# A change to a kernel

A Trainium2 kernel in raw Bass. Each change is traced through the code before it is run; then its result is given, and at the end why.

## The inputs

From the reference program:

~~~python
kernel_name = 'mk_xattn_ffn_d4_seqx_r8_99d41a'
~~~

The reference program's inputs, by name, type and shape:

~~~text
x: float32 [64, 64, 128]
ctx_1024: float32 [64, 64, 128]
mask_BxS2_bk0: bool [64, 64]
L0_xattn_Wq: float32 [128, 8]
L0_xattn_bq: float32 [8]
L0_xattn_Wout: float32 [128, 128]
L0_xattn_bout: float32 [128]
L0_ffn_Wr: float32 [128, 8]
L0_ffn_W1: float32 [8, 128, 512]
L0_ffn_W2: float32 [8, 512, 128]
L1_xattn_ifgate_w: float32 [16, 384]
L1_xattn_ifgate_b: float32 [16]
L1_xattn_outnorm_w: float32 [128]
L1_ffn_router_w: float32 [8, 128]
L1_ffn_router_b: float32 [8]
L1_ffn_lang_w: float32 [4, 128]
L1_ffn_lang_b: float32 [4]
L1_ffn_w1: float32 [8, 128, 512]
L1_ffn_b1: float32 [8, 512]
L1_ffn_w2: float32 [8, 512, 128]
L1_ffn_b2: float32 [8, 128]
L2_xattn_Wq: float32 [128, 128]
L2_xattn_bq: float32 [128]
L2_xattn_Wk: float32 [128, 128]
L2_xattn_bk: float32 [128]
L2_xattn_Wv: float32 [128, 128]
L2_xattn_bv: float32 [128]
L2_xattn_Wo: float32 [128, 128]
L2_xattn_bo: float32 [128]
L2_ffn_gate_w: float32 [16, 128]
L2_ffn_Wg: float32 [16, 512, 128]
L2_ffn_Wu: float32 [16, 512, 128]
L2_ffn_Wd: float32 [16, 128, 512]
L2_ffn_Sg: float32 [256, 128]
L2_ffn_Su: float32 [256, 128]
L2_ffn_Sd: float32 [128, 256]
L3_xattn_q_w: float32 [128, 128]
L3_xattn_q_b: float32 [128]
L3_xattn_kv_w: float32 [128, 256]
L3_xattn_kv_b: float32 [256]
L3_xattn_proj_w: float32 [128, 128]
L3_xattn_proj_b: float32 [128]
L3_ffn_rw1: float32 [128, 512]
L3_ffn_rb1: float32 [512]
L3_ffn_rw2: float32 [512, 8]
L3_ffn_rb2: float32 [8]
L3_ffn_W1: float32 [8, 128, 512]
L3_ffn_b1: float32 [8, 512]
L3_ffn_W2: float32 [8, 512, 128]
L3_ffn_b2: float32 [8, 128]
~~~

## The kernel

This version passes the check below. Parts that the changes do not touch are left out, as marked.

~~~python
from contextlib import ExitStack
import concourse.bass as bass
from concourse import mybir
STAGES = 8
ALU = mybir.AluOpType
ACT = mybir.ActivationFunctionType
F32 = mybir.dt.float32
I32 = mybir.dt.int32
U8 = mybir.dt.uint8
BF16 = mybir.dt.bfloat16
AX = mybir.AxisListType
P = 128
B, S, D = 64, 64, 128
T = B * S
NT = T // P
CH = 512
NC = T // CH
TPC = CH // P
FF = 512
HS = FF // P
LN_EPS = 1e-5
# ... lines 22 to 28 stand in the diff
class Kernel:
    def __init__(self, nc, ctx, dram):
        self.nc, self.ctx, self.dram, self.sems, self.old_sems = nc, ctx, dram, [], []
        self.x = self.sb("x", [P, NT, D])
        self.xn_rows = self.sb("xn", [P, NT, GROW])
        self.xn = self.xn_rows[:, :, 0:D]
        self.xnT = self.sb("xnT", [P, T])
        self.stats = self.sb("stats", [P, NT, 6])
        self.ctxT = self.sb("ctxT", [P, T])
        self.ident = self.sb("ident", [P, P])
        self.spare = self.sb("spare", [1, 1])
        self.ones = self.sb("ones", [P, P])
        self.psum = ctx.enter_context(nc.psum_tensor("psum", [P, 8 * CH], F32))
        self.bank = [self.psum[:, i * CH:(i + 1) * CH] for i in range(8)]
    def sb(self, name, shape, dt=F32):
        return self.ctx.enter_context(self.nc.sbuf_tensor(name, shape, dt))
    def sem(self, name):
        self.sems.append(self.nc.alloc_semaphore(name=name))
        return self.sems[-1]
    def end_stage(self):
        self.old_sems, self.sems = self.sems, []
# ... lines 50 to 52 left out
    def load_root_table(self):
        self.nc.scalar.activation(self.spare[:], self.zeros[0:1, 0:1], ACT.Sqrt)
    def scratch(self, name, shape):
        return self.nc.dram_tensor(name, shape, F32, kind="Internal").ap()
class Steps:
    def __init__(self, eng, sem):
        self.eng, self.sem, self.n = eng, sem, 0
# ... lines 60 to 63 left out
def flat(ap):
    return ap.rearrange("p a b -> p (a b)")
def tile_stats(k, j):
    return k.nc.vector.bn_stats(k.stats[:, j, :], k.x[:, j, :])
def load_inputs(k):
# ... lines 69 to 72 left out
    k.zeros = k.sb("zeros", [P, XROW])
    tables, attention_tables = make_tables(k), make_attention_tables(k)
    rows = k.dram["x"].rearrange("b s d -> (b s) d").rearrange("(j p) d -> p j d", p=P)
# ... lines 76 to 115 left out
class Weights:
# ... lines 117 to 120 left out
    def sb(self, name, shape, dt=F32):
        return self.st.enter_context(self.k.nc.sbuf_tensor(f"{self.tag}_{name}", shape, dt))
# ... lines 123 to 151 left out
class MlstmWeights(Weights):
# ... lines 153 to 155 left out
        self.w, self.bias = self.sb("w", [P, 2, 3, 32]), self.sb("bias", [P, 2])
# ... lines 157 to 161 left out
    def fetch(self, sp):
# ... lines 163 to 165 left out
        for q in range(2):
            sp.dma_start(self.w[:, q, :, 0:8], dram["ifgate_wT"].rearrange("(i d) g -> d i g", i=3)[:, :, q * 8:(q + 1) * 8]).then_inc(self.loaded, 16)
            rows = dram["L1_xattn_ifgate_b"][q * 8:(q + 1) * 8].rearrange("(d o) -> d o", o=1)
# ... lines 169 to 194 left out
        self.bias = self.sb("bias", [P, D])
        self.wv_turned, self.wvo, self.bv_rows = self.sb("wv_turned", [P, D]), self.sb("wvo", [P, D]), self.sb("bv_rows", [P, P])
        self.row_f, self.row = self.sb("row_f", [2, P]), self.sb("row", [2, P], BF16)
# ... lines 198 to 207 left out
class ContextOfMasked:
# ... lines 209 to 243 left out
    def project_value(self, pe, c):
# ... lines 245 to 247 left out
        for t in range(TPC):
            at = (c * TPC + t) * P
# ... lines 250 to 290 left out
class ChoiceWeights(Weights):
    TOTAL, NX, W, SS = 64, 16, 32, 2
# ... lines 293 to 356 left out
        zeros = self.k.zeros[:, 0:self.w.VB].rearrange("p (o c w) -> p o c w", o=1, w=self.w.VW)
# ... lines 358 to 395 left out
def layer_norm(k, n, w):
# ... lines 397 to 402 left out
    with ExitStack() as st:
# ... lines 404 to 409 left out
        with nc.Block() as block:
            @block.vector
            def _(dve):
                s = k.stats
                TT, TS, STT = nc.vector.tensor_tensor, nc.vector.tensor_scalar, nc.vector.scalar_tensor_tensor
# ... lines 415 to 434 left out
                def copy(g):
                    dve.wait_ge(turned, g + 1)
                    nc.vector.tensor_copy(k.xnT[:, g * CH:(g + 1) * CH], k.bank[g][:]).then_inc(copied["dve"], 1)
# ... lines 438 to 468 left out
            def _(act):
# ... lines 470 to 472 left out
                def copy(g):
                    act.wait_ge(turned, g + 1)
                    nc.scalar.copy(k.xnT[:, g * CH:(g + 1) * CH], k.bank[g][:]).then_inc(copied["act"], 1)
# ... lines 476 to 484 left out
def autocorrelation_attention(k, weights):
    nc = k.nc
    DH, TOP, W = 8, 11, 32
    ROW = T // 4
    HALF = ROW // 2
    BC = B // 4
    with ExitStack() as st:
        def sb(name, shape, dt=F32):
            return st.enter_context(nc.sbuf_tensor(f"a0_{name}", shape, dt))
        def sem(name):
            return k.sem(f"a0_{name}")
# ... lines 496 to 514 left out
        with nc.Block() as block:
# ... lines 516 to 537 left out
            def _(pe):
                pe.wait_ge(wl, weights.TOTAL)
                pe.wait_ge(k.ctx_loaded, 16)
                for i, src in enumerate((k.xnT, k.ctxT)):
                    for r in range(2):
                        for c in range(4):
                            at = c * ROW + r * HALF
# ... lines 545 to 548 left out
                for n in range(BC):
                    ns = slice(n * S, (n + 1) * S)
                    for c in range(4):
                        rows = slice(c * W, (c + 1) * W)
                        nc.tensor.matmul(k.bank[4 + c][0:S, 0:S], qk[rows, 1, ns], qk[rows, 0, ns], start=n == 0, stop=n == BC - 1)
                    for c in range(4):
                        rows = slice(c * W, (c + 1) * W)
# ... lines 556 to 597 left out
            def _(dve):
# ... lines 599 to 622 left out
                for g in range(NC):
                    dve.wait_ge(om, g + 1)
                    xs = flat(k.x[:, g * TPC:(g + 1) * TPC, :])
# ... lines 626 to 629 left out
def wait(eng, sem, value):
    if not isinstance(value, int) or value > 0:
        eng.wait_ge(sem, value)
# ... lines 633 to 636 left out
def make_tables(k):
# ... lines 638 to 648 left out
    def fill(pool):
# ... lines 650 to 669 left out
        while w < NT:
            pool.wait_ge(made, n)
            nc.gpsimd.tensor_scalar(k.tokval[:, w:2 * w], k.tokval[:, 0:w], float(2 ** w), None, ALU.mult).then_inc(made, 1)
            n, w = n + 1, 2 * w
    return fill
def bc(ap, shape, axis):
    names = list("abcd"[:len(ap.shape)])
    if axis == len(names):
        src = " ".join(names[:-1]) + f" ({names[-1]} o)"
    else:
        src = " ".join(names[:axis]) + f" (o {names[axis]}) " + " ".join(names[axis + 1:])
    out = names[:axis] + ["o"] + names[axis:]
    return ap.rearrange(f"{src} -> {' '.join(out)}", o=1).broadcast_to(shape)
class Moe:
    def __init__(self, k, tag, choices, w1, w2, act, b1=None, b1_rows=None, b2=None):
        self.k, self.tag, self.choices, self.act = k, tag, choices, act
        self.w1, self.w2, self.b1, self.b1_rows, self.b2 = w1, w2, b1, b1_rows, b2
        self.packed = choices * NT
        self.parts = self.packed + NE - 1
def route(k, st, m, weights, beside=None):
    nc, tag = k.nc, m.tag
    def sb(name, shape, dt=F32):
        return st.enter_context(nc.sbuf_tensor(f"{tag}_{name}", shape, dt))
    SH = (P, NT, NE)
    GR = 8
    N, W = m.parts, 32
    ROWS_OF = m.choices * NT
    SHIFT = 17 if m.choices == 2 else 18
    lg = m.lg
    m.cols = m.packed
# ... lines 700 to 706 stand in the diff
            return tmp.enter_context(nc.sbuf_tensor(f"{tag}_{name}", shape, dt))
        t1, t2, oh1, oh2, any_ = [tb(n, [P, NT, NE]) for n in ("t1", "t2", "oh1", "oh2", "any")]
        mx = tb("mx", [P, 4, NT])
        gate = tb("gate", [P, 2, NT])
        cnt, cum, exc, slotv = [tb(n, [P, NE, NT]) for n in ("cnt", "cum", "exc", "slotv")]
        small = tb("small", [P, 3, NE])
        smalli = tb("smalli", [P, 3, NE], I32)
        part_rows, part_cols = tb("part_rows", [P, 2, P]), tb("part_cols", [P, 2, P])
        begun, below = tb("begun", [P, 4, N]), tb("below", [P, N])
        tile_f, tile_no = tb("tile_f", [1, N]), tb("tile_no", [1, 2, N], I32)
        slot, sloti, sloti2 = tb("slot", [P, 2, NT]), tb("sloti", [P, 2, NT], I32), tb("sloti2", [P, 2, NT], I32)
# ... lines 718 to 723 left out
        ti, choice_i = [tb(n, [P, m.cols], I32) for n in ("ti", "choice_i")]
# ... lines 725 to 735 left out
        with nc.Block() as block:
# ... lines 737 to 743 left out
            def _(dve):
                step = Steps(dve, steps)
                TT, TS, RED = nc.vector.tensor_tensor, nc.vector.tensor_scalar, nc.vector.tensor_reduce
# ... lines 747 to 773 left out
                first, n_e, cut, off = exc[:, :, 0], small[:, 0], small[:, 1], small[:, 2]
                first_i, rest_i, tile_i = [smalli[:, i] for i in range(3)]
                def rows(block, lo=0):
# ... lines 777 to 788 left out
                STT = nc.vector.scalar_tensor_tensor
                TT(part_rows[:, 0].rearrange("p (b w) -> p b w", w=W)[:, :, 0:NE], bc(tile_i, (P, P // W, NE), 1),
                   bc(off, (P, P // W, NE), 1), ALU.add).then_inc(rows_made, 1)
                STT(out=rows(1, 1), in0=cut[:, 1:], scalar=float(P), in1=n_e[:, 0:NE - 1], op0=ALU.mult, op1=ALU.add).then_inc(rows_made, 1)
                STT(out=rows(2), in0=cut, scalar=float(P), in1=n_e, op0=ALU.mult, op1=ALU.add).then_inc(rows_made, 1)
                nc.vector.tensor_copy(rows(3), cut).then_inc(rows_made, 1)
                step(TT(slotv[:], k.bank[0][:, 0:NE * NT].rearrange("p (j e) -> p e j", e=NE), exc[:], ALU.add))
                for c, hot in enumerate((oh1, oh2)[:m.choices]):
                    step(TT(t1[:], hot[:], slotv[:].rearrange("p e j -> p j e"), ALU.mult))
                    step(RED(slot[:, c, :], t1[:], AX.X, ALU.add))
                n = m.choices
                step(nc.vector.tensor_copy(sloti[:, 0:n], slot[:, 0:n]))
# ... lines 801 to 806 left out
                late_step = Steps(dve, late)
                def begin_parts():
                    dve.wait_ge(rows_turned, 2)
                    late_step(nc.vector.tensor_copy(part_cols[:].rearrange("p a b -> p (a b)"), k.bank[7][:, 0:2 * P]))
                    TS(begun[:], k.part_no[:, :, 0:N], part_cols[:, 0, 0:1], None, ALU.is_ge).then_inc(parts_begun, 1)
                def finish_parts():
                    dve.wait_ge(parts_found, 1)
                    expert, upto, off_at, from_ = [k.bank[7][:, b * N:(b + 1) * N] for b in (0, 2, 3, 1)]
                    TT(m.mine[:], k.slot_at[:, 0:N], from_, ALU.is_ge).then_inc(late, 1)
                    TT(below[:], k.slot_at[:, 0:N], upto, ALU.is_lt).then_inc(late, 1)
                    TT(tile_f[:], k.iota_f[0:1, 0:N], off_at[0:1], ALU.subtract).then_inc(late, 1)
                    late_step.n += 3
                    dve.wait_ge(late, late_step.n)
                    TT(m.mine[:], m.mine[:], below[:], ALU.mult).then_inc(late, 1)
                    TS(tile_no[:, 0], tile_f[:], float(m.packed - 1), None, ALU.min).then_inc(late, 1)
# ... lines 822 to 829 stand in the diff
                    TT(picked[:, g % 2], col_of[:], bc(fii[:, js], (P, m.cols, GR), 1), ALU.is_equal).then_inc(tile_hot, 1)
                    TT(ohr[:, g % 2], row_of[:], bc(fri[:, js], (P, P, GR), 1), ALU.is_equal).then_inc(tile_hot, 1)
                    dve.wait_ge(tile_hot, 2 * g + 2)
                    TT(ohi[:, g % 2], picked[:, g % 2], bc(tokv[:, js], (P, m.cols, GR), 1), ALU.mult).then_inc(oh, 1)
                    if g == TURN:
                        begin_parts()
                    if g == FINISH:
                        finish_parts()
                if m.b1 is not None:
                    dve.wait_ge(b1_turned, 1)
                    late_step(nc.vector.tensor_copy(m.b1[:], k.bank[0][:, 0:NE * HS]))
                dve.wait_ge(one_used, NG)
                late_step(TS(ti[:], k.bank[1][:, 0:m.cols].bitcast(I32), SHIFT, None, ALU.arith_shift_right))
                TS(m.dst[:], ti[:], -float(CODE0 * ROWS_OF), None, ALU.add).then_inc(late, 1)
                late_step.n += 1
                if m.choices == 2:
                    late_step(TS(choice_i[:], ti[:], 1, None, ALU.bitwise_and))
                    TS(m.src[:], m.dst[:], 1, None, ALU.arith_shift_right)
                    TS(m.second[:], choice_i[:], 0.0, None, ALU.add)
            @block.gpsimd
            def _(pool):
# ... lines 851 to 855 left out
                nc.gpsimd.memset(part_rows[:, 1, 1:NE], float(FF)).then_inc(tables, 1)
                if beside is not None:
                    beside.pool(pool)
            @block.scalar
            def _(act):
# ... lines 861 to 866 left out
                if beside is not None:
                    beside.scalar_rest(act)
            @block.tensor
            def _(pe):
                if beside is not None:
                    beside.tensor_first(pe)
                pe.wait_ge(steps, count_any(m))
                nc.tensor.matmul(k.bank[0][:, 0:NE * NT], k.tri[:], flat(any_[:]), start=True, stop=True)
                nc.tensor.matmul(k.bank[0][:, NE * NT:], k.ones[:], flat(any_[:]), start=True, stop=True).then_inc(rk, 1)
                if beside is not None:
# ... lines 877 to 879 left out
                for i in range(2):
                    nc.tensor.transpose(k.bank[7][:, i * P:(i + 1) * P], part_rows[:, i, :], k.ident[:]).then_inc(rows_turned, 1)
                for g in range(NG):
                    pe.wait_ge(oh, g + 1)
                    for u in range(GR):
                        at = g * GR + u
                        last = nc.tensor.matmul(k.bank[1][:, 0:m.cols], ohr[:, g % 2, :, u], ohi[:, g % 2, :, u],
                                                start=at == 0, stop=at == NT * m.choices - 1)
                    last.then_inc(one_used, 1)
                    if g == TURN + 1:
                        pe.wait_ge(parts_begun, 1)
                        nc.tensor.matmul(k.bank[7][:, 0:4 * N], part_cols[:, 1, :], flat(begun[:]), start=True, stop=True).then_inc(parts_found, 1)
                    if g == NG - 2 and m.b1 is not None:
                        pe.wait_ge(wl, 16 * len(weights))
                        nc.tensor.transpose(k.bank[0][:, 0:NE * HS], m.b1_rows[:], k.ident[0:NE * HS, 0:NE * HS]).then_inc(b1_turned, 1)
def count_any(m):
    return 13
# ... lines 897 to 920 stand in the diff
        back = [k.sem(f"{tag}_y_back{q}") for q in range(PARTS)]
        second, whole, pool_added, stored = [k.sem(f"{tag}_{s}") for s in ("second_added", "first_added", "first_added_by_pool", "out_stored")]
        QUARTER = TP * m.choices * D
        results = [(m.w1, m.w2)[q // 2][:, q % 2 * QUARTER:(q % 2 + 1) * QUARTER].rearrange("p (j c d) -> p j c d", j=TP, c=m.choices)
# ... lines 925 to 937 stand in the diff
        def wait_whole(eng, q):
            eng.wait_ge((whole, pool_added)[q % 2], q // 2 + 1)
        with nc.Block() as block:
# ... lines 941 to 948 stand in the diff
                if out is not None:
                    for q in range(PARTS):
                        wait_whole(sp, q)
                        sp.dma_start(out[:, tiles(q), :], k.x[:, tiles(q), :]).then_inc(stored, 16)
                    sp.wait_ge(stored, 16 * PARTS)
            @block.gpsimd
# ... lines 955 to 973 stand in the diff
                        pool.wait_ge(second, q + 1)
                    add(nc.gpsimd, 0, q).then_inc(pool_added, 1)
# ... lines 976 to 1136 stand in the diff
                        tile_stats(k, q * TP + t)
                for q in range(PARTS):
                    if m.choices == 2:
                        add(nc.vector, 1, q).then_inc(second, 1)
                        dve.wait_ge(second, q + 1)
                    if q % 2 == 0:
                        add(nc.vector, 0, q).then_inc(whole, 1)
                    elif out is None and q == 1:
                        measure(0)
                if out is None:
                    for q in range(1, PARTS):
                        measure(q)
def token_logits(k, tag, lg, w, cols, loaded, total, bias=None):
    nc = k.nc
    W = 32
# ... lines 1152 to 1185 left out
def moe_top1(k, weights):
    nc = k.nc
    with ExitStack() as st:
        def sb(name, shape, dt=F32):
            return st.enter_context(nc.sbuf_tensor(name, shape, dt))
        w1, w2 = sb("f0_w1", [P, NE * FF]), sb("f0_w2", [P, NE * FF])
# ... lines 1192 to 1228 left out
def mlstm(k, weights):
    nc = k.nc
    NH, DH, CAP = 8, 16, 15.0
    G, W = NH // 2, 32
    HW = DH + 1
    VW = 2 * HW
    VB = G * VW
    ROW = T // 4
    HALF = ROW // 2
    with ExitStack() as st:
        def sb(name, shape, dt=F32):
            return st.enter_context(nc.sbuf_tensor(f"a1_{name}", shape, dt))
        def sem(name):
            return k.sem(f"a1_{name}")
        TT, TS, STT = nc.vector.tensor_tensor, nc.vector.tensor_scalar, nc.vector.scalar_tensor_tensor
        w, bias, gain, v2 = weights.w, weights.bias, weights.gain, weights.v2
# ... lines 1245 to 1247 left out
        rows4 = sb("rows", [P, 4, 2, HALF])
        pre_i, pre_f, lfc, top = [rows4[:, n] for n in range(4)]
        keep, cut = sb("keep", [P, HALF]), sb("cut", [P, HALF])
# ... lines 1251 to 1283 left out
        def within(m, n):
            return not isinstance(m, int) or m < n
# ... lines 1286 to 1291 left out
        def load_maxima(eng, p):
            for u in range(2):
                for b in range(2):
                    at = 4 * u + 2 * b + p
                    src = d_m.rearrange("(g p) (m u b t) -> p u b m g t", p=2, u=2, b=2, t=S)[p, u, b]
# ... lines 1297 to 1302 left out
        with nc.Block() as block:
# ... lines 1304 to 1318 left out
            def _(pool):
# ... lines 1320 to 1343 left out
                def body(m, u):
                    wait(pool, s_done, m - 1)
                    g.tensor_tensor(qs[u][:], k.xnT[:, bass.ds(m * P, P)], k.ones[:], ALU.mult)
                    g.tensor_tensor(km[u][:], bc(k.ctxT[:, bass.ds(m * P, P)].rearrange("d (b s) -> d b s", b=2), (P, 2, 2, S), 2),
                                    parity[:].rearrange("d (o h w) -> d o h w", o=1, w=1).broadcast_to((P, 2, 2, S)), ALU.mult).then_inc(km_ready, 1)
                    if reached(m, 3):
                        norm(m - 3, 1 - u)
# ... lines 1351 to 1353 left out
                for c in range(NT // 8):
                    js = slice(8 * c, 8 * c + 8)
                    pool.wait_ge(scaled, c + 1)
                    xs = flat(k.x[:, js, :])
                    g.tensor_tensor(xs, hg[:, js].rearrange("p j h d -> p (j h d)"), xs, ALU.add).then_inc(x_added, 1)
            @block.tensor
            def _(pe):
                pe.wait_ge(w_ready, 1)
                for q in (1, 0):
                    for i, src in enumerate((k.xnT, k.ctxT)):
                        for r in range(2):
                            for c in range(4):
                                at = c * ROW + r * HALF
# ... lines 1367 to 1385 left out
                def scores(m, u):
                    pe.wait_ge(km_ready, m + 1)
                    wait(pe, p_ready, m)
                    for b in range(2):
                        for g in range(G):
                            rows = slice(W * g, W * (g + 1))
# ... lines 1392 to 1404 left out
                def body(m, u):
                    if within(m, NT - 1):
                        scores(m + 1, 1 - u)
                    weigh(m, u)
                    if within(m, NT - 2):
                        decay(m + 2, u)
# ... lines 1411 to 1465 left out
                def body(m, u):
                    if within(m, NT - 1):
                        decay(m + 1, 1 - u)
                    evacuate(m, u)
# ... lines 1470 to 1521 left out
                def body(m, u):
                    if reached(m, 4):
                        square_sum(m - 4, u)
                    multiply(m, u)
                    if within(m, NT - 1):
                        shift(m + 1, 1 - u)
# ... lines 1528 to 1562 left out
        def sb(name, shape, dt=F32):
            return st.enter_context(nc.sbuf_tensor(f"f1_{name}", shape, dt))
        w1, w2 = sb("w1", [P, NE * FF]), sb("w2", [P, NE * FF])
        b1, b1_rows, b2 = sb("b1", [P, NE * HS]), sb("b1_rows", [NE * HS, P]), sb("b2", [P, NE * D])
# ... lines 1567 to 1607 left out
        def sb(name, shape, dt=F32):
            return st.enter_context(nc.sbuf_tensor(f"f3_{name}", shape, dt))
        w1, w2 = sb("w1", [P, NE * FF]), sb("w2", [P, NE * FF])
        b1, b1_rows, b2 = sb("b1", [P, NE * HS]), sb("b1_rows", [NE * HS, P]), sb("b2", [P, NE * D])
# ... lines 1612 to 1618 left out
        up, act_done, down, copied, turned = [k.sem("f3_router_" + s) for s in (
            "up_done", "relu_done", "second_done", "logits_copied", "logits_turned")]
# ... lines 1621 to 1677 left out
        def sb(name, shape, dt=F32):
            return st.enter_context(nc.sbuf_tensor(f"a2_{name}", shape, dt))
        def sem(name):
            return k.sem(f"a2_{name}")
# ... lines 1682 to 1686 left out
        dropped, zeroed, biased, q_done, q_out, s_done, maxed, shifted, expd, summed, inverted, turned, pT_ready, pv, added = [sem(n) for n in (
            "masks_made", "weights_zeroed", "x_biased", "q_done", "q_copied", "scores_done", "maximum_found", "scores_shifted", "exp_done",
            "sums_done", "sums_inverted", "weights_turned", "turned_copied", "pv_done", "x_added")]
# ... lines 1690 to 1823 left out
        def sb(name, shape, dt=F32):
            return st.enter_context(nc.sbuf_tensor(f"a3_{name}", shape, dt))
        def sem(name):
            return k.sem(f"a3_{name}")
# ... lines 1828 to 1831 left out
        row_f, row = sb("row_f", [2, P]), sb("row", [2, P], BF16)
        slot = sb("slot", [P, NS])
# ... lines 1834 to 1871 left out
                def body(m, u):
                    if isinstance(m, int):
                        pool.wait_ge(q_out, m // TPC + 1)
                    wait(pool, s_done, m - 1)
                    ts = bass.ds(m * P, P)
                    g.tensor_tensor(qr[u][:], qT[:, ts], k.ones[:], ALU.mult)
                    g.tensor_tensor(km[u][:], bc(kT[:, ts].rearrange("d (b s) -> d b s", b=2), (P, 2, NS, S), 2),
                                    slot[:].rearrange("d (o h w) -> d o h w", o=1, w=1).broadcast_to((P, 2, NS, S)), ALU.mult).then_inc(kq_ready, 1)
                    xs = flat(k.x[:])[:, bass.ds(m * D, D)]
                    g.tensor_tensor(xs, xs, pb[:], ALU.add).then_inc(x_biased, 1)
# ... lines 1882 to 1928 left out
                def body(m, u):
                    if not is_last(m):
                        scores(m + 1, 1 - u)
                    if not early(m, 2):
                        turn_heads(m - 2, u)
                    if not early(m, 1):
                        weigh(m - 1, 1 - u)
                    if not early(m, 2):
                        project_out(m - 2, u)
                    turn(m, u)
# ... lines 1939 to 1970 left out
                def body(m, u):
                    if not early(m, 2):
                        copy_heads(m - 2, u)
                    copy_turned(m, u)
                    if not is_last(m):
                        exp(m + 1, 1 - u)
# ... lines 1977 to 2017 left out
                def body(m, u):
                    if not is_last(m):
                        shift(m + 1, 1 - u)
                    if not early(m, 2):
                        add(m - 2)
                    if not early(m, 1):
                        divide(m - 1, 1 - u)
                    if not early(m, 2):
                        measure(m - 2)
# ... lines 2027 to 2046 left out
        def sb(name, shape, dt=F32):
            return st.enter_context(nc.sbuf_tensor(f"f2_{name}", shape, dt))
        def sem(name):
            return k.sem(f"f2_{name}")
        TT, TS, RED, CP = nc.vector.tensor_tensor, nc.vector.tensor_scalar, nc.vector.tensor_reduce, nc.vector.tensor_copy
# ... lines 2052 to 2076 left out
        slots = sb("slots", [P, HI, EG])
        bits = sb("bits", [P, EG, CT], I32)
        token = sb("token", [P, NX, CT], I32)
        xs = sb("xs", [P, 2, CT, XROW])
        kept = sb("kept", [P, 2, CT])
        xsT = sb("xsT", [P, 2, CAP])
# ... lines 2083 to 2093 left out
        gathered = [[sem(f"gathered{u}{t}") for t in range(CT)] for u in range(2)]
        scattered, loaded = sem("scattered"), [sem(f"w_loaded{u}") for u in range(2)]
        turned, xsT_ready, up, gelu, mul, down, y_ready, scores_kept = [sem(s) for s in (
            "x_turned", "x_copied", "up_done", "gelu_done", "multiplied", "down_done", "y_ready", "scores_kept")]
# ... lines 2098 to 2174 left out
                def gather(e):
                    if e % EG == 0:
                        pool.wait_ge(tokens_ready, e // EG + 1)
                    for t in range(CT):
                        nc.gpsimd.indirect_dma_start(xs[:, e % 2, t, :], None, k.d_xs,
                                                     bass.IndirectOffsetOnAxis(token[:, e, t:t + 1], 0)).then_inc(gathered[e % 2][t], 16)
# ... lines 2181 to 2288 left out
                def body(i, group=0, end=False):
                    for u in range(2):
                        e = 2 * i + u
                        ahead = (i + u, 1 - u)
                        more = not (end and u)
                        for s in range(1, HS - 1):
                            up_slice(i, u, s)
                        if more:
                            turn(*ahead)
                        up_slice(i, u, HS - 1)
                        if more:
                            up_slice(*ahead, 0)
                        if group and u == 0:
                            rank(group)
                        if group and u:
                            invert(group, 1)
                        pe.wait_ge(mul, HS * e + HS)
                        wait(pe, y_ready, e)
                        for t in range(CT):
                            for s in range(HS):
                                last = nc.tensor.matmul(k.bank[6][:, t * P:(t + 1) * P], h[:, s, t * P:(t + 1) * P], wd[:, u, s, :],
                                                        start=s == 0, stop=s == HS - 1)
                        last.then_inc(down, 1)
                        if group and u == 0:
                            invert(group, 0)
                    if group:
                        invert(group, 2)
                        invert(group, 3)
                        place(group)
# ... lines 2318 to 2350 left out
                def copy(i, u):
                    e = 2 * i + u
                    act.wait_ge(turned, e + 1)
                    wait(act, up, HS * (e - 1))
                    nc.scalar.copy(xsT[:, u, :], k.bank[0][:]).then_inc(xsT_ready, 1)
                def body(i, end=False):
                    for u in range(2):
                        e = 2 * i + u
                        for s in range(HS):
                            if s == HS - 1 and not (end and u):
                                copy(i + u, 1 - u)
                            act.wait_ge(up, HS * e + s + 1)
                            wait(act, mul, HS * e + s - 1)
                            nc.scalar.activation(g[:, s % 2, :], k.bank[1 + s % 2][:], ACT.Gelu).then_inc(gelu, 1)
# ... lines 2365 to 2562 left out
~~~

## The check

Each version is built for the chip and then run in the instruction-level simulator with its race detector on. The run must end, and the outputs must be finite and agree with the reference within bounds. A version can fail by a data race, a semaphore race, a deadlock, NaN or inf, wrong values, a read of memory that it has not written, or a refusal by the build. The simulator fills memory that was never written with NaN and refuses most reads of bytes that still belong to an earlier tile. The race detector takes semaphore waits and drains, with what follows from them, as order. Queue order serves between TensorE's matmuls and transposes, except in the row-tile case below; on another engine it does not order a compute instruction's write after an earlier compute instruction's read, whatever the distance. It also counts as data races, when nothing orders them, two engines on one PSUM bank and 32-partition quadrant, reads included; two matmuls from different row tiles of one tiling mode into one bank and quadrant; and two Pool instructions in which different Q7 cores both read or both write the same 16 partitions, the cores being counted from each operand's start partition. A wait on an engine's compute instruction covers its earlier compute instructions. Most reads of SBUF or PSUM bytes last written under another tensor's name are refused, padding included.

## Change 1, to the kernel above

~~~diff
--- before.py
+++ after.py
@@ -22,7 +22,7 @@
 BIG = 3.0e38
 NE = 8
 YROWS = 2 * T
-SEG_RING = 16
+SEG_RING = 32
 CODE0 = 63
 XROW = 144
 GROW = D + 2
@@ -700,7 +700,7 @@
     m.second = sb("second", [P, m.cols])
     m.dst = sb("dst", [P, m.cols], I32)
     m.src = sb("src", [P, m.cols], I32) if m.choices == 2 else m.dst
-    m.expert, m.code = sb("expert", [1, N], I32), sb("code", [1, N], I32)
+    m.expert, m.code, m.pair = [sb(name, [1, N], I32) for name in ("expert", "code", "pair")]
     m.mine = sb("mine", [P, N])
     with ExitStack() as tmp:
         def tb(name, shape, dt=F32):
@@ -822,8 +822,10 @@
                     late_step.n += 2
                     dve.wait_ge(late, late_step.n)
                     late_step(TS(tile_no[:, 1], tile_no[:, 0], SEG_RING - 1, None, ALU.bitwise_and))
-                    TT(m.code[:], expert[0:1], tile_no[:, 1], ALU.add)
                     nc.vector.tensor_copy(m.expert[:], expert[0:1])
+                    late_step(TT(m.code[:], expert[0:1], tile_no[:, 1], ALU.add))
+                    STT(out=m.pair[:, 0:N - 2], in0=expert[0:1, 2:N], scalar=float(SEG_RING), in1=m.code[:, 0:N - 2], op0=ALU.mult, op1=ALU.add)
+                    nc.vector.tensor_copy(m.pair[:, N - 2:], m.code[:, N - 2:])
                 for g in range(NG):
                     js = slice(g * GR, (g + 1) * GR)
                     wait(dve, one_used, g - 1)
@@ -897,24 +899,26 @@
 def experts(k, m, out=None, beside=None):
     nc, tag = k.nc, m.tag
     M, N = m.packed, m.parts
-    RX, RY, RT = 28, SEG_RING, 4
+    RX, RY, RT, RP = TPC, SEG_RING, 4, 16
     LATE = NE - 1
+    LOOPED = M // TPC - 2
+    CLEARED = 16 * RY // TPC
     BH, BY = (k.bank[4], k.bank[5]), (k.bank[6], k.bank[7])
     with ExitStack() as st:
         def sb(name, shape, dt=F32):
             return st.enter_context(nc.sbuf_tensor(f"{tag}_{name}", shape, dt))
         xs = sb("xs", [P, RX, GROW])
-        slot_gate, part_gate = sb("slot_gate", [P, RY]), sb("part_gate", [P, RT])
+        slot_gate, part_gate, gate_tmp = sb("slot_gate", [P, RY]), sb("part_gate", [P, RT]), sb("gate_tmp", [P, TPC])
         xsT = sb("xsT", [P, RT, P])
         w1e = sb("w1e", [P, RT, FF])
         hpre = sb("hpre", [P, 2, HS, P]) if m.b1 is not None else None
         hT = sb("hT", [P, RT, HS, P])
         y = sb("y", [P, RY, D])
         y_sum = sb("y_sum", [P, RT, D]) if m.b2 is not None else None
-        gathered = [k.sem(f"{tag}_gathered{u}") for u in range(RX)]
-        scattered = [k.sem(f"{tag}_scattered{u}") for u in range(RY)]
-        x_turned, x_copied, w_copied, up, biased, activated, down, y_ready, gate_kept, y_summed, y_cleared, part_gated, first_turned = [k.sem(f"{tag}_{s}") for s in (
-            "x_turned", "x_copied", "w_copied", "up_done", "biased", "activated", "down_done", "y_ready", "gate_kept", "y_summed",
+        gathered = [k.sem(f"{tag}_gathered{u}") for u in range(TPC)]
+        scattered = [k.sem(f"{tag}_scattered{u}") for u in range(TPC)]
+        x_turned, x_copied, w_copied, up, biased, activated, down, y_ready, gates_kept, gates_scaled, y_summed, y_cleared, part_gated, first_turned = [k.sem(f"{tag}_{s}") for s in (
+            "x_turned", "x_copied", "w_copied", "up_done", "biased", "activated", "down_done", "y_ready", "gates_kept", "gates_scaled", "y_summed",
             "y_cleared", "part_gated", "first_turned")]
         up_read = activated if m.b1 is None else biased
         PARTS, TP = 4, NT // 4
@@ -925,13 +929,18 @@
                    for q in range(PARTS)]
         def tiles(q):
             return slice(q * TP, (q + 1) * TP)
-        def code_of(eng, n):
-            code = eng.value_load(m.code[0:1, n:n + 1], min_val=0, max_val=(NE - 1) * FF + RY - 1)
-            return eng.snap(code & ((NE - 1) * FF)), eng.snap(code & (RY - 1))
         def last_part(t):
             return min(t + LATE, N - 1)
-        def landed(eng, sems, t):
-            eng.wait_ge(sems[t % len(sems)], 16 * (t // len(sems) + 1))
+        def row_landed(eng, g, u):
+            eng.wait_ge(gathered[u], 16 * (g + 1))
+        def fours(eng, body):
+            body(0)
+            with eng.Fori(1, LOOPED) as i:
+                body(i)
+            for i in range(LOOPED, (N + TPC - 1) // TPC):
+                body(i)
+        def within(n, limit):
+            return not isinstance(n, int) or n < limit
         def add(eng, c, q):
             eng.wait_ge(back[q], 16)
             return eng.tensor_tensor(k.x[:, tiles(q), :], results[q][:, :, c, :], k.x[:, tiles(q), :], ALU.add)
@@ -941,8 +950,8 @@
             @block.sync
             def _(sp):
                 sp.wait_ge(w_copied, N)
-                for u in range(RY):
-                    sp.wait_ge(scattered[u], 16 * len(range(u, M, RY)))
+                for u in range(TPC):
+                    sp.wait_ge(scattered[u], CLEARED + 16 * len(range(u, M, TPC)))
                 rows = k.d_y[0:m.choices * T, :].rearrange("(p j c) d -> p j c d", j=NT, c=m.choices)
                 for q in range(PARTS):
                     sp.dma_start(results[q], rows[:, tiles(q)]).then_inc(back[q], 16)
@@ -955,19 +964,21 @@
             def _(pool):
                 def gather(t):
                     nc.gpsimd.indirect_dma_start(xs[:, t % RX, :], None, k.d_xn,
-                                                 bass.IndirectOffsetOnAxis(m.src[:, t:t + 1], 0)).then_inc(gathered[t % RX], 16)
+                                                 bass.IndirectOffsetOnAxis(m.src[:, t:t + 1], 0)).then_inc(gathered[t % TPC], 16)
                 def scatter(t):
+                    pool.wait_ge(scattered[t % TPC], CLEARED + 16 * (t // TPC))
                     nc.gpsimd.indirect_dma_start(k.d_y, bass.IndirectOffsetOnAxis(m.dst[:, t:t + 1], 0),
-                                                 y[:, t % RY, :], None).then_inc(scattered[t % RY], 16)
-                for t in range(RX):
-                    gather(t)
-                for t in range(M):
-                    if t + RX < M:
-                        pool.wait_ge(x_turned, t + 1)
-                        pool.wait_ge(gate_kept, t + 1)
-                        gather(t + RX)
-                    pool.wait_ge(y_ready, last_part(t) + 1)
-                    scatter(t)
+                                                 y[:, t % RY, :], None).then_inc(scattered[t % TPC], 16)
+                BEHIND = 3
+                for g in range(M // TPC + BEHIND):
+                    for t in range(g * TPC, min((g + 1) * TPC, M)):
+                        if g:
+                            pool.wait_ge(x_turned, t - TPC + 1)
+                            pool.wait_ge(gates_kept, g)
+                        gather(t)
+                    for t in range(max((g - BEHIND) * TPC, 0), (g - BEHIND + 1) * TPC):
+                        pool.wait_ge(y_ready, last_part(t) + 1)
+                        scatter(t)
                 nc.gpsimd.drain()
                 for q in range(1, PARTS, 2):
                     if m.choices == 2:
@@ -976,161 +987,176 @@
             @block.tensor
             def _(pe):
                 def expert_of(n):
-                    return pe.value_load(m.expert[0:1, n:n + 1], min_val=0, max_val=(NE - 1) * FF)
+                    return pe.value_load(m.expert[0:1, bass.ds(n, 1)], min_val=0, max_val=(NE - 1) * FF)
                 def turn_x(g):
-                    if g >= RY // TPC:
-                        pe.wait_ge(x_copied, last_part(g * TPC + TPC - 1 - RY) + 1)
-                    for t in range(g * TPC, (g + 1) * TPC):
-                        landed(pe, gathered, t)
-                        nc.tensor.transpose(k.psum[:, t % RY * P:(t % RY + 1) * P], xs[:, t % RX, 0:D], k.ident[:]).then_inc(x_turned, 1)
-                def up_proj(n):
-                    u = n % RT
+                    if not isinstance(g, int) or g >= RP // TPC:
+                        pe.wait_ge(x_copied, g * TPC + TPC - RP + LATE)
+                    for u in range(TPC):
+                        row_landed(pe, g, u)
+                        nc.tensor.matmul(k.psum[:, bass.ds(((g & 3) * TPC + u) * P, P)], xs[:, u, 0:D], k.ident[:], start=True, stop=True).then_inc(x_turned, 1)
+                def turn_first(n):
+                    for t in range(n + 1):
+                        row_landed(pe, 0, t)
+                        nc.tensor.transpose(BY[n][:, t * P:(t + 1) * P], xs[:, t, 0:D], k.ident[:]).then_inc(first_turned, 1)
+                def up_proj(n, u):
                     pe.wait_ge(w_copied, n + 1)
                     pe.wait_ge(x_copied, n + 1)
                     wait(pe, up_read, n - 1)
                     for s in range(HS):
-                        last = nc.tensor.matmul(BH[n % 2][:, s * P:(s + 1) * P], w1e[:, u, s * P:(s + 1) * P],
-                                                xsT[:, u, :], start=True, stop=True)
+                        last = nc.tensor.matmul(BH[u % 2][:, s * P:(s + 1) * P], w1e[:, u % RT, s * P:(s + 1) * P],
+                                                xsT[:, u % RT, :], start=True, stop=True)
                     last.then_inc(up, 1)
-                def down_proj(n, e):
+                def down_proj(n, u, e):
                     pe.wait_ge(activated, n + 1)
                     wait(pe, y_ready, n - 1)
                     for s in range(HS):
-                        last = nc.tensor.matmul(BY[n % 2][:, 0:D], hT[:, n % RT, s, :], m.w2[:, bass.ds(e + s * D, D)],
+                        last = nc.tensor.matmul(BY[u % 2][:, 0:D], hT[:, u, s, :], m.w2[:, bass.ds(e + s * D, D)],
                                                 start=s == 0, stop=s == HS - 1)
                     last.then_inc(down, 1)
-                def turn_first(n):
-                    for t in range(n + 1):
-                        landed(pe, gathered, t)
-                        nc.tensor.transpose(BY[n][:, t * P:(t + 1) * P], xs[:, t, 0:D], k.ident[:]).then_inc(first_turned, 1)
+                def body(i):
+                    for u in range(TPC):
+                        n = TPC * i + u
+                        if within(n, N):
+                            e = expert_of(n)
+                            if within(n + 2, N):
+                                up_proj(n + 2, u + 2)
+                            if u == 1 and isinstance(i, int) and i == 0:
+                                turn_x(1)
+                            if u == 3 and within(i + 2, M // TPC):
+                                turn_x(i + 2)
+                            down_proj(n, u, e)
                 if beside is not None:
                     beside.tensor_last(pe)
                 turn_first(0)
-                up_proj(0)
+                up_proj(0, 0)
                 turn_first(1)
                 if beside is not None:
                     pe.wait_ge(beside.v_out, NC)
                 turn_x(0)
-                up_proj(1)
-                for n in range(N):
-                    e = expert_of(n)
-                    if n + 2 < N:
-                        up_proj(n + 2)
-                    if n % TPC == 1 and n - 1 + TPC < M:
-                        turn_x(n // TPC + 1)
-                    down_proj(n, e)
+                up_proj(1, 1)
+                fours(pe, body)
             @block.scalar
             def _(act):
-                codes, slots = {}, {}
                 def read_code(n):
-                    codes[n], slots[n] = code_of(act, n)
-                def copy_x(n):
-                    slot = slots.pop(n)
-                    act.wait_ge(x_turned, min(n // TPC * TPC + TPC, M))
+                    code = act.value_load(m.code[0:1, bass.ds(n, 1)], min_val=0, max_val=(NE - 1) * FF + RY - 1)
+                    return act.snap(code & ((NE - 1) * FF)), act.snap(code & (RP - 1))
+                def copy_x(n, u, slot):
+                    act.wait_ge(x_turned, min(n // TPC * TPC + TPC, M) if isinstance(n, int) else n - u % TPC + TPC)
                     wait(act, up, n - RT + 1)
-                    nc.scalar.copy(xsT[:, n % RT, :], k.psum[:, bass.ds(slot * P, P)]).then_inc(x_copied, 1)
-                def copy_first(n):
-                    slot = slots.pop(n)
+                    nc.scalar.copy(xsT[:, u % RT, :], k.psum[:, bass.ds(slot * P, P)]).then_inc(x_copied, 1)
+                def copy_first(n, slot):
                     act.wait_ge(first_turned, (1, 3)[n])
                     src = BY[0][:, 0:P] if n == 0 else BY[1][:, bass.ds(act.snap(slot & 1) * P, P)]
                     nc.scalar.copy(xsT[:, n, :], src).then_inc(x_copied, 1)
-                def copy_w(n):
-                    nc.scalar.copy(w1e[:, n % RT, :], m.w1[:, bass.ds(codes.pop(n), FF)]).then_inc(w_copied, 1)
-                def activate(n):
+                def copy_w(u, e):
+                    nc.scalar.copy(w1e[:, u % RT, :], m.w1[:, bass.ds(e, FF)]).then_inc(w_copied, 1)
+                def activate(n, u):
                     wait(act, down, n - RT + 1)
                     if m.b1 is None:
                         act.wait_ge(up, n + 1)
-                        src = BH[n % 2][:]
+                        src = BH[u % 2][:]
                     else:
                         act.wait_ge(biased, n + 1)
-                        src = hpre[:, n % 2].rearrange("p s t -> p (s t)")
-                    nc.scalar.activation(hT[:, n % RT].rearrange("p s t -> p (s t)"), src, m.act).then_inc(activated, 1)
+                        src = hpre[:, u % 2].rearrange("p s t -> p (s t)")
+                    nc.scalar.activation(hT[:, u % RT].rearrange("p s t -> p (s t)"), src, m.act).then_inc(activated, 1)
+                def body(i):
+                    for u in range(TPC):
+                        n = TPC * i + u
+                        if within(n + 3, N):
+                            e, slot = read_code(n + 3)
+                            copy_x(n + 3, u + 3, slot)
+                            copy_w(u + 3, e)
+                        if within(n + 2, N):
+                            activate(n + 2, u + 2)
                 nc.scalar.activation(k.spare[:], k.zeros[0:1, 0:1], m.act)
-                for n in range(2):
-                    read_code(n)
-                    copy_w(n)
+                e0, slot0 = read_code(0)
+                copy_w(0, e0)
+                e1, slot1 = read_code(1)
+                copy_w(1, e1)
                 if beside is not None:
                     beside.scalar_last(act)
-                copy_first(0)
-                copy_first(1)
-                read_code(2)
-                copy_w(2)
-                activate(0)
-                copy_x(2)
-                read_code(3)
-                copy_w(3)
-                activate(1)
-                for n in range(N):
-                    if n + 3 < N:
-                        copy_x(n + 3)
-                    if n + 2 < N:
-                        activate(n + 2)
-                    if n + 4 < N:
-                        read_code(n + 4)
-                        copy_w(n + 4)
+                copy_first(0, slot0)
+                copy_first(1, slot1)
+                e2, slot2 = read_code(2)
+                copy_w(2, e2)
+                activate(0, 0)
+                copy_x(2, 2, slot2)
+                activate(1, 1)
+                fours(act, body)
                 if out is None:
                     k.load_root_table()
             @block.vector
             def _(dve):
-                codes = {}
-                def bias(n):
+                def read_codes(n):
+                    pair = dve.value_load(m.pair[0:1, bass.ds(n, 1)], min_val=0, max_val=(NE - 1) * FF * (RY + 1) + RY - 1)
+                    return dve.snap((pair >> 12) & ((NE - 1) * HS)), dve.snap((pair >> 2) & ((NE - 1) * D)), dve.snap(pair & (RY - 1))
+                def bias(n, u, column):
                     dve.wait_ge(up, n + 1)
                     wait(dve, activated, n - 1)
-                    nc.vector.tensor_tensor(hpre[:, n % 2], BH[n % 2][:].rearrange("p (s t) -> p s t", s=HS),
-                                            bc(m.b1[:, bass.ds(codes[n][0] >> 7, HS)], (P, HS, P), 2), ALU.add).then_inc(biased, 1)
-                def keep_gate(t):
-                    landed(dve, gathered, t)
-                    wait(dve, part_gated, last_part(t - RY) + 1 if t >= RY else 0)
-                    row, at = xs[:, t % RX], slot_gate[:, t % RY:t % RY + 1]
+                    nc.vector.tensor_tensor(hpre[:, u % 2], BH[u % 2][:].rearrange("p (s t) -> p s t", s=HS),
+                                            bc(m.b1[:, bass.ds(column, HS)], (P, HS, P), 2), ALU.add).then_inc(biased, 1)
+                def keep_gates(g):
+                    for u in range(TPC):
+                        row_landed(dve, g, u)
+                    wait(dve, part_gated, TPC * g - TPC)
+                    rows = xs[:]
+                    at = slot_gate[:, bass.ds((g & (RY // TPC - 1)) * TPC, TPC)]
                     if m.choices == 1:
-                        nc.vector.tensor_scalar(at, row[:, D:D + 1], 1.0, None, ALU.mult).then_inc(gate_kept, 1)
+                        nc.vector.tensor_scalar(at, rows[:, :, D], 1.0, None, ALU.mult).then_inc(gates_kept, 1)
                     else:
-                        nc.vector.scalar_tensor_tensor(out=at, in0=row[:, D + 1:D + 2], scalar=m.second[:, t:t + 1],
-                                                       in1=row[:, D:D + 1], op0=ALU.mult, op1=ALU.add).then_inc(gate_kept, 1)
-                def gate_part(n):
-                    dve.wait_ge(gate_kept, min(n, M - 1) + 1)
+                        wait(dve, gates_kept, g)
+                        nc.vector.tensor_tensor(gate_tmp[:], rows[:, :, D + 1], m.second[:, bass.ds(TPC * g, TPC)], ALU.mult).then_inc(gates_scaled, 1)
+                        dve.wait_ge(gates_scaled, g + 1)
+                        nc.vector.tensor_tensor(at, gate_tmp[:], rows[:, :, D], ALU.add).then_inc(gates_kept, 1)
+                def clear_y(g):
+                    if not isinstance(g, int) or g:
+                        for u in range(TPC):
+                            dve.wait_ge(scattered[u], 16 * (g + 1))
+                    nc.vector.memset(flat(y[:])[:, bass.ds((g & (RY // TPC - 1)) * TPC * D, TPC * D)], 0.0).then_inc(y_cleared, 1)
+                def gate_part(n, u, group, slot):
+                    dve.wait_ge(gates_kept, group + 1)
                     wait(dve, y_ready, n - RT + 1)
-                    nc.vector.tensor_tensor(part_gate[:, n % RT:n % RT + 1], slot_gate[:, bass.ds(codes[n][1], 1)], m.mine[:, n:n + 1],
+                    nc.vector.tensor_tensor(part_gate[:, u:u + 1], slot_gate[:, bass.ds(slot, 1)], m.mine[:, bass.ds(n, 1)],
                                             ALU.mult).then_inc(part_gated, 1)
-                def clear_y(t):
-                    if t >= RY:
-                        landed(dve, scattered, t - RY)
-                    nc.vector.memset(y[:, t % RY, :], 0.0).then_inc(y_cleared, 1)
-                def add_part(n):
-                    e, slot = codes.pop(n)
+                def add_part(n, u, group, column, slot):
                     dve.wait_ge(down, n + 1)
-                    src = BY[n % 2][:, 0:D]
+                    src = BY[u % 2][:, 0:D]
                     if m.b2 is not None:
                         wait(dve, y_ready, n - RT + 1)
-                        nc.vector.tensor_tensor(y_sum[:, n % RT, :], src, m.b2[:, bass.ds(e >> 2, D)], ALU.add).then_inc(y_summed, 1)
+                        nc.vector.tensor_tensor(y_sum[:, u, :], src, m.b2[:, bass.ds(column, D)], ALU.add).then_inc(y_summed, 1)
                         dve.wait_ge(y_summed, n + 1)
-                        src = y_sum[:, n % RT, :]
+                        src = y_sum[:, u, :]
                     dve.wait_ge(part_gated, n + 1)
-                    dve.wait_ge(y_cleared, min(n, M - 1) + 1)
+                    dve.wait_ge(y_cleared, group + 1)
                     wait(dve, y_ready, n)
                     rows = y[:, bass.ds(slot, 1), :].rearrange("p o d -> p (o d)")
-                    nc.vector.scalar_tensor_tensor(out=rows, in0=src, scalar=part_gate[:, n % RT:n % RT + 1], in1=rows,
+                    nc.vector.scalar_tensor_tensor(out=rows, in0=src, scalar=part_gate[:, u:u + 1], in1=rows,
                                                    op0=ALU.mult, op1=ALU.add).then_inc(y_ready, 1)
-                for t in range(RY):
-                    clear_y(t)
-                for n in range(3):
-                    codes[n] = code_of(dve, n)
-                for n in range(2):
-                    keep_gate(n)
-                    if m.b1 is not None:
-                        bias(n)
-                keep_gate(2)
-                for n in range(N):
-                    if n + 2 < N and m.b1 is not None:
-                        bias(n + 2)
-                    if n + 3 < N:
-                        codes[n + 3] = code_of(dve, n + 3)
-                    if n + 3 < M:
-                        keep_gate(n + 3)
-                    if RY <= n < M:
-                        clear_y(n)
-                    gate_part(n)
-                    add_part(n)
+                def body(i):
+                    group = min(i, M // TPC - 1) if isinstance(i, int) else i
+                    for u in range(TPC):
+                        n = TPC * i + u
+                        if within(n, N):
+                            column, from_, slot = read_codes(n)
+                            if within(n + 2, N) and m.b1 is not None:
+                                bias(n + 2, u + 2, column)
+                            gate_part(n, u, group, slot)
+                            add_part(n, u, group, from_, slot)
+                            if u == 1 and isinstance(i, int) and i == 0:
+                                keep_gates(1)
+                            if u == 3 and within(i + 2, M // TPC):
+                                keep_gates(i + 2)
+                            if u == 2 and within(i + 1, M // TPC):
+                                clear_y(i + 1)
+                for u in range(TPC):
+                    nc.vector.memset(slot_gate[:, u:u + 1], 0.0).then_inc(scattered[u], CLEARED)
+                clear_y(0)
+                if m.b1 is not None:
+                    for n in range(2):
+                        e = dve.value_load(m.expert[0:1, n:n + 1], min_val=0, max_val=(NE - 1) * FF)
+                        bias(n, n, dve.snap(e >> 7))
+                keep_gates(0)
+                fours(dve, body)
                 def measure(q):
                     wait_whole(dve, q)
                     for t in range(TP):
~~~

### Trace

1. Hunks in order.
 - `SEG_RING` goes from 16 to 32 (tile ring and code mask).
 - `m.pair`, an int32 `[1, N]`, is added.
 - `finish_parts` waits after `m.code`, then builds `m.pair` from PSUM bank 7 and `m.code`.
 - In `experts`, `RX` becomes 4, `RY` 32 and `RP` 16. New are `LOOPED`, `CLEARED`, `gate_tmp` and `gates_scaled`; `gates_kept` replaces `gate_kept`; `gathered` and `scattered` shrink to four each.
 - `fours` runs groups of four parts with a runtime loop.
 - The SP wait adds `CLEARED`.
 - Pool interleaves gathers and scatters, three groups behind.
 - PE turns x by matmul into banks 0 to 3.
 - Act and DVE bodies are re-indexed. DVE memsets `slot_gate` with an increment of 128 on `scattered`.

2. Constants. NT = 32, so M is 32 or 64 and N is 39 or 71. `LOOPED` is 6 or 14 and `CLEARED` is 16*32/4 = 128. For M = 32, `fours` runs body 0, loop 1 to 5, tail 6 to 9. In the loop n reaches 23 and n+3 = 26 < 39, so `within` being true for registers is right there. i+2 reaches 7, the last group. For M = 64, i+2 reaches 15, also the last. In the tail, i = 6 gives i+2 = 8, refused, while `clear_y(7)` still runs.

3. Is `m.pair` decoded right? It holds expert[n+2]*32 + expert[n] + tile. Experts are multiples of 512, so the fields are bits 14 to 16, bits 9 to 11 and bits 0 to 4. `(pair >> 12) & 28` gives 4*expert[n+2], the b1 column. `(pair >> 2) & 896` gives 128*expert[n], the b2 column. `pair & 31` is the tile. The maximum is below 2^17, exact in fp32. `m.code` is awaited through `late_step` before the STT reads it, with one PSUM input. The last two columns are copied from `m.code`, and no bias needs n+2 there. Every column of `m.pair` is written in the block before its reads.

4. PE ring in PSUM. Group g fills bank g & 3. The wait is `g * TPC + TPC - RP + LATE` = 4g-5. Tile 4g-13 has last part 4g-6, so count 4g-5 covers it. Parts still to be copied are 4g-5 and up, with tiles from 4g-12, group g-3. Part 4g waits for `x_turned` 4g+4. So Act can be reading banks of groups g-3 to g-1 while PE writes g: four different banks. Loop i = 1 gives g = 3 and a wait for 7, met by Act's `copy_x(6)` in body 0, which needs `x_turned` 8. The matmul `xs.T @ ident` is a transpose, with fp32 output and `start=True`.

5. Act's group wait. In the loop `n - u % TPC + TPC` with argument u = 6, n = 4i+6 gives 4i+8; with u = 3 it gives 4i+4. Both are the group's end. Writing xsT and w1e slot (n+3)%4 waits for `up` at n, so part n-1 has been used. `activate(n+2)` waits for `down` at n-1, freeing its hT slot.

6. The xs ring of four: can a gather overwrite an unread row? `gather(t)` waits for `x_turned` t-3 and `gates_kept` g. The first covers PE's read of tile t-4 and the earlier `turn_first`; the second covers DVE's reads of group g-1. Both consumers have passed their `gathered` wait by then, so the next +16 cannot meet an older wait.

7. Deadlock between Pool and the rest. At trip g Pool issues gathers for g, then scatters group g-3, whose last wait is `y_ready` 4g-1, that is parts up to 4g-2. PE reaches `down_proj(4g-2)` at body g-1, u = 2, before `turn_x(g+1)` at u = 3. DVE's `keep_gates(g)` stands in body g-2, u = 3, and its gather is issued already. Trip g = 3 needs `y_ready` 11, with groups 0 to 3 gathered; that suffices. Group 1 starts up too: `turn_x(1)` at n = 1 needs gathers that wait only for `turn_x(0)` and `keep_gates(0)`. In the tail, `last_part` gives N as the highest wait. No cycle.

8. Scatter counts. The memset sets each `scattered[u]` to 128 and `scatter(t)` waits for 128 + 16*(t//4), so no DMA increment can precede the memset's. `clear_y(g)` waits for 16*(g+1): for g = 1 to 7 that is at most 128, met by the memset; for g = 8 it is 144, the first scatter of that slot; for g = 15, 256. Tiles 4(g-8)+u match. SP waits for 128 + 16*8 or 128 + 16*16. The Trainium skill says a DMA semaphore must be 0 at first DMA use, whereas it is 128 here. The same page also gives a hazard of counts filled by other transfers, which the Pool wait excludes, but it does not tie the start at 0 to that; whether a builder check objects to a count of 128 is not shown. This stays a risk.

9. DVE write-after-read.
 - `slot_gate`: `keep_gates(g)` waits for `part_gated` 4g-4, above the needed 4g-21, and the count is reached by program position (after part 4i+3 with g = i+2).
 - `gate_tmp`: `wait(dve, gates_kept, g)` precedes its rewrite, and `gates_scaled` its read.
 - `part_gate` and `y_sum`: both wait for `y_ready` n-3, so part n-4 is done.
 - `y`: the accumulate waits for `y_ready` n and `y_cleared` group+1; a reused slot's clear follows its scatter, which followed `y_ready`.

10. Memset of `slot_gate[:, u]` against `keep_gates(0)`, which writes the same four columns: ordered? With two choices the wait on `gates_scaled` 1 covers the earlier memsets before the second instruction writes. With one choice only the `gathered` waits stand between, and they do not depend on DVE. This is a write after a write on one engine, with the `clear_y(0)` memset between. The check names only write after read as unordered by that queue. The skill's measured same-engine staleness concerns reads, and it vanished with one intervening DVE op. The value is the later write in queue order. It remains a possible data race, not a certain one.

11. Space and the rest. xs loses 24*130*4 = 12480 bytes per partition, y gains 8192, so `experts` shrinks; `m.pair` adds at most 284 bytes of data. Semaphore count falls. The implementation of `Fori` is not printed; bodies using register indices already exist elsewhere in the kernel.

12. Weighing. Indices, rings and counts agree on the first, middle and last trips. The risks are the `slot_gate` double write (step 10) and the builder's view of the 128 increment. The riskiest new access is PE's overwrite of a PSUM group, closed by `pe.wait_ge(x_copied, g * TPC + TPC - RP + LATE)`. The forecast is a pass, with a data race as the main alternative.

Verdict before the run: it passes the check (chance of passing: 69 in 100).

### Result

The version failed with a data race.

~~~text
RaceCondition: Single-core race (core 0)
WRITE(f0_slot_gate) without proper synchronization with prior op WRITE(f0_slot_gate) which is DVE instruction #228, but this WRITE is only synchronized with DVE instructions through #227.
Prior Instruction I-3300 : DVE Memset out=[dt.float32@f0_slot_gate_set:[[32, 128], [1, 1]]] mode=Const constant=0  update:S[f0_scattered0]+=128
Current Instruction I-3309 : DVE TensorScalarPtr wait:S[f0_gathered3]>=16 out=[dt.float32@f0_slot_gate_set:[[32, 128], [1, 4]]] in=[dt.float32@f0_xs_set+128:[[520, 128], [130, 4]], 1] op0=AluOpType.mult reverse0=False op1=AluOpType.bypass reverse1=False apply_transpose=False is_tensor_scalar_addr=False is_scalar_tensor_tensor=False is_tensor_tensor_scan=False negate_second_output=False  update:S[f0_gates_kept]++1
~~~

## Trying a fix

Step 10 found it: I-3300 clears column 0 of `f0_slot_gate` as DVE #228, and I-3309 rewrites columns 0 to 3 after only `gathered` waits, ordered through #227. `keep_gates(0)` needs a DVE wait; `y_cleared` 1, raised by `clear_y(0)`, covers all four memsets.

~~~diff
--- before.py
+++ after.py
@@ -1156,4 +1156,5 @@
                         e = dve.value_load(m.expert[0:1, n:n + 1], min_val=0, max_val=(NE - 1) * FF)
                         bias(n, n, dve.snap(e >> 7))
+                dve.wait_ge(y_cleared, 1)
                 keep_gates(0)
                 fours(dve, body)
~~~

`clear_y(0)` follows the four memsets on DVE, so waiting for its increment orders them all before `keep_gates(0)`. It waits on nothing itself, so no cycle arises, and the next `y_cleared` increment comes after the new wait. The remaining risk is a fault hidden until now in the runtime loop or in the two-choice and biased layers, whose counts agree on paper. A pass is likelier than not. Chance of passing: 77 in 100.

The patched version stopped with an error in the simulator.

~~~text
RuntimeError: Attempt to update semaphore #124 f0_scattered0 in software dma but it must start at 0 and instead its value is 128
~~~

### A second try, on top of the first

The run reports no `slot_gate` race; another fault that it hid now shows. The first patch kept the increment by `CLEARED`, 16 * 32 / 4 = 128, on `scattered`. The first scatter's software DMA found `f0_scattered0` at 128, where it must start at 0: the risk left open in step 8. The 128 existed only so that `clear_y` could use one count, 16 * (g + 1), in a runtime loop. Without it the count is 16 * (g - 7), and none is needed below g = 8. A repair must keep these semaphores DMA-only; this one parts the two cases: the DVE loop is cut at i = 7, where g = 8 begins. The memsets, the wait added for them and every `CLEARED` go; `keep_gates` writes each column before it is read.

~~~diff
--- before.py
+++ after.py
@@ -903,5 +903,4 @@
     LATE = NE - 1
     LOOPED = M // TPC - 2
-    CLEARED = 16 * RY // TPC
     BH, BY = (k.bank[4], k.bank[5]), (k.bank[6], k.bank[7])
     with ExitStack() as st:
@@ -934,8 +933,11 @@
         def row_landed(eng, g, u):
             eng.wait_ge(gathered[u], 16 * (g + 1))
-        def fours(eng, body):
+        def fours(eng, body, cut=LOOPED):
             body(0)
-            with eng.Fori(1, LOOPED) as i:
+            with eng.Fori(1, min(cut, LOOPED)) as i:
                 body(i)
+            if cut < LOOPED:
+                with eng.Fori(cut, LOOPED) as i:
+                    body(i, True)
             for i in range(LOOPED, (N + TPC - 1) // TPC):
                 body(i)
@@ -952,5 +954,5 @@
                 sp.wait_ge(w_copied, N)
                 for u in range(TPC):
-                    sp.wait_ge(scattered[u], CLEARED + 16 * len(range(u, M, TPC)))
+                    sp.wait_ge(scattered[u], 16 * len(range(u, M, TPC)))
                 rows = k.d_y[0:m.choices * T, :].rearrange("(p j c) d -> p j c d", j=NT, c=m.choices)
                 for q in range(PARTS):
@@ -967,5 +969,5 @@
                                                  bass.IndirectOffsetOnAxis(m.src[:, t:t + 1], 0)).then_inc(gathered[t % TPC], 16)
                 def scatter(t):
-                    pool.wait_ge(scattered[t % TPC], CLEARED + 16 * (t // TPC))
+                    wait(pool, scattered[t % TPC], 16 * (t // TPC))
                     nc.gpsimd.indirect_dma_start(k.d_y, bass.IndirectOffsetOnAxis(m.dst[:, t:t + 1], 0),
                                                  y[:, t % RY, :], None).then_inc(scattered[t % TPC], 16)
@@ -1109,8 +1111,8 @@
                         dve.wait_ge(gates_scaled, g + 1)
                         nc.vector.tensor_tensor(at, gate_tmp[:], rows[:, :, D], ALU.add).then_inc(gates_kept, 1)
-                def clear_y(g):
-                    if not isinstance(g, int) or g:
+                def clear_y(g, reused=False):
+                    if reused or (isinstance(g, int) and g >= RY // TPC):
                         for u in range(TPC):
-                            dve.wait_ge(scattered[u], 16 * (g + 1))
+                            dve.wait_ge(scattered[u], 16 * (g - RY // TPC + 1))
                     nc.vector.memset(flat(y[:])[:, bass.ds((g & (RY // TPC - 1)) * TPC * D, TPC * D)], 0.0).then_inc(y_cleared, 1)
                 def gate_part(n, u, group, slot):
@@ -1133,5 +1135,5 @@
                     nc.vector.scalar_tensor_tensor(out=rows, in0=src, scalar=part_gate[:, u:u + 1], in1=rows,
                                                    op0=ALU.mult, op1=ALU.add).then_inc(y_ready, 1)
-                def body(i):
+                def body(i, reused=False):
                     group = min(i, M // TPC - 1) if isinstance(i, int) else i
                     for u in range(TPC):
@@ -1148,7 +1150,5 @@
                                 keep_gates(i + 2)
                             if u == 2 and within(i + 1, M // TPC):
-                                clear_y(i + 1)
-                for u in range(TPC):
-                    nc.vector.memset(slot_gate[:, u:u + 1], 0.0).then_inc(scattered[u], CLEARED)
+                                clear_y(i + 1, reused)
                 clear_y(0)
                 if m.b1 is not None:
@@ -1156,7 +1156,6 @@
                         e = dve.value_load(m.expert[0:1, n:n + 1], min_val=0, max_val=(NE - 1) * FF)
                         bias(n, n, dve.snap(e >> 7))
-                dve.wait_ge(y_cleared, 1)
                 keep_gates(0)
-                fours(dve, body)
+                fours(dve, body, RY // TPC - 1)
                 def measure(q):
                     wait_whole(dve, q)
~~~

Each `scattered` semaphore now starts at 0 and only scatters raise it, by 16, each after the previous count. With M = 32 there is no reuse and one loop; with M = 64 the loops cover i = 1 to 6 and 7 to 13, and `clear_y(8)` waits for 16, `clear_y(15)` for 128. New risks are a second DVE loop with its own registers, and faults in later steps or layers that the stop at the first scatter hid. A pass is likelier than not. Chance of passing: 70 in 100.

The patched version passed the check.

The patch cures both faults: with the memsets gone, `keep_gates(0)` is the first writer of `slot_gate`, and DMAs alone raise `scattered`. The passing run (the patched version was not run on a chip) tested all hunks together and proves none alone. It gives up one count for all clears and one DVE loop when M = 64. An untried alternative was a separate semaphore, preset for the first eight groups and raised by Pool once a group's scatters had landed.

## Why change 1 failed

The check's own rule decides the first fault: waits and drains make order, and queue order serves only TensorE pairs. Before the change `keep_gate` wrote each column first. On a chip harm is unclear: the Trainium skill calls VectorE's queue strict FIFO.

The second rule is the skill's and, for a software DMA, the simulator's: a DMA semaphore must be 0 at first DMA use. Before, scatters alone raised `scattered`.

The trace in hindsight. Step 10 found the exact pair, then let it go: "The check names only write after read as unordered by that queue." That is true of the one clause, but it does not order the pair. Order comes from semaphore waits and drains, and queue order is granted only between TensorE instructions; the write-after-read clause adds no licence for write after write on DVE. Step 10 had already shown that no wait covering the memset stood between the two in the one-choice case, so the race was certain, not "possible". Its remark on staleness bears on the chip, not on the detector.

Step 12 repeats the error by ranking the race as an alternative. Step 8 quoted the rule on a DMA semaphore's start value and then left it as "a risk"; it was a second certain failure, which the first message hid and the run of the first try reported. The counts in steps 4, 7 and 9 hold, and step 10 is right that `gates_scaled` orders the two-choice path.

To carry over. When a write on an engine other than TensorE is followed there by another write of the same bytes, find the wait or drain that covers the first on every branch, including first trips where the `wait` helper drops a non-positive count. Under this check, same-queue order does not close the pair. Do not preset a semaphore that a software DMA will raise: it must be 0 at the first DMA use.
